# A change to a kernel

A Trainium2 kernel in Tile. Each change is traced through the code before it is run; then its result is given, and at the end why.

## The inputs

The reference program's inputs, by name, type and shape:

~~~text
L0_attn_x: float32 [32, 256, 128]
L0_attn_norm_gamma: float32 [128]
L0_attn_norm_beta: float32 [128]
L0_attn_in_w: float32 [128, 768]
L0_attn_in_b: float32 [768]
L0_attn_conv_w: float32 [256, 1, 3]
L0_attn_conv_b: float32 [256]
L0_attn_A_log: float32 [256, 64]
L0_attn_B_p: float32 [256, 64]
L0_attn_C_p: float32 [256, 64]
L0_attn_D_p: float32 [256]
L0_attn_out_w: float32 [256, 128]
L0_attn_out_b: float32 [128]
L0_ffn_gate_w: float32 [16, 128]
L0_ffn_Wg: float32 [16, 256, 128]
L0_ffn_Wu: float32 [16, 256, 128]
L0_ffn_Wd: float32 [16, 128, 256]
L0_ffn_Ws_g: float32 [256, 128]
L0_ffn_Ws_u: float32 [256, 128]
L0_ffn_Ws_d: float32 [128, 256]
L1_attn_qkv_w: float32 [128, 384]
L1_attn_qkv_b: float32 [384]
L1_attn_gate_w: float32 [128, 128]
L1_attn_gate_b: float32 [128]
L1_attn_ln_g: float32 [128]
L1_attn_ln_b: float32 [128]
L1_ffn_gate_w: float32 [128, 8]
L1_ffn_gate_b: float32 [8]
L1_ffn_w1: float32 [8, 128, 512]
L1_ffn_b1: float32 [8, 512]
L1_ffn_w2: float32 [8, 512, 128]
L1_ffn_b2: float32 [8, 128]
L1_ffn_ws1: float32 [128, 512]
L1_ffn_bs1: float32 [512]
L1_ffn_ws2: float32 [512, 128]
L1_ffn_bs2: float32 [128]
L2_attn_W_dq: float32 [128, 32]
L2_attn_W_uq: float32 [32, 128]
L2_attn_W_dkv: float32 [128, 32]
L2_attn_W_uk: float32 [32, 128]
L2_attn_W_uv: float32 [32, 128]
L2_attn_W_o: float32 [128, 128]
L2_ffn_base_W: float32 [128, 128]
L2_ffn_base_b: float32 [128]
L2_ffn_shared_A: float32 [16, 128]
L2_ffn_shared_B: float32 [128, 16]
L2_ffn_routed_A: float32 [6, 16, 128]
L2_ffn_routed_B: float32 [6, 128, 16]
L2_ffn_router_W: float32 [6, 128]
L2_ffn_router_b: float32 [6]
L3_attn_W_in: float32 [128, 128]
L3_attn_b_in: float32 [128]
L3_attn_W_out: float32 [128, 128]
L3_attn_b_out: float32 [128]
L3_attn_decay: float32 []
L3_attn_mix: float32 []
L3_ffn_in_proj_w: float32 [384, 128]
L3_ffn_in_proj_b: float32 [384]
L3_ffn_out_proj_w: float32 [128, 128]
L3_ffn_out_proj_b: float32 [128]
L3_ffn_ln1_g: float32 [128]
L3_ffn_ln1_b: float32 [128]
L3_ffn_ln2_g: float32 [128]
L3_ffn_ln2_b: float32 [128]
L3_ffn_w_group: float32 [128, 4]
L3_ffn_b_group: float32 [4]
L3_ffn_w_expert: float32 [4, 128, 2]
L3_ffn_b_expert: float32 [4, 2]
L3_ffn_w1: float32 [8, 128, 256]
L3_ffn_b1: float32 [8, 256]
L3_ffn_w2: float32 [8, 256, 128]
L3_ffn_b2: float32 [8, 128]
~~~

## The kernel

This version passes the check below. Parts that the changes do not touch are left out, as marked.

~~~python
from contextlib import ExitStack
import numpy as np
import concourse.bass as bass
import concourse.tile as tile
from concourse import mybir
# ... lines 6 to 11 stand in the diff
PSUM = bass.MemoryType.PSUM
DRAM = bass.MemoryType.DRAM
P = 128
NB, SEQ, D = 32, 256, 128
NT = NB * SEQ // P
NBLK = NT // 4
LN_EPS = 1e-5
NEG = -1e30
class Ctx:
    def __init__(self, tc, ins, es):
        self.tc, self.nc, self.ins = tc, tc.nc, ins
        nc = self.nc
        self.cp = es.enter_context(tc.tile_pool(name="persist", bufs=1))
        cp = self.cp
        self.x = cp.tile([P, NT, D], F32, name="x_sb")
        self.ident = cp.tile([P, P], F32, name="ident")
        make_identity(nc, self.ident)
        self.ones = cp.tile([1, P], F32, name="ones_row")
        nc.gpsimd.memset(self.ones, 1.0)
    def pool(self, es, name, bufs=1, space=None):
        kw = {} if space is None else {"space": space}
        return es.enter_context(self.tc.tile_pool(name=name, bufs=bufs, **kw))
    def load(self, pool, name, src=None, shape=None, eng=None):
        src = self.ins[name] if src is None else src
        t = pool.tile(list(shape or src.shape), F32, name=f"w_{name}")
# ... lines 37 to 42 left out
    def rsqrt(self, pool, v, tag):
        nc = self.nc
        shape = list(v.shape)
        r = pool.tile(shape, F32, name=f"r_{tag}")
        t = pool.tile(shape, F32, name=f"t_{tag}")
# ... lines 48 to 51 left out
        nc.vector.tensor_scalar(t, t, -0.5, 1.5, ALU.mult, ALU.add)
        nc.vector.tensor_mul(r, r, t)
        return r
    def ln_stats(self, pool, src, tag, double=False):
        nc = self.nc
        st = pool.tile([P, NT, 6], F32, name=f"st_{tag}")
        for j in range(NT):
            nc.vector.bn_stats(st[:, j, :], src[:, j, :])
        mean = pool.tile([P, NT], F32, name=f"mean_{tag}")
        dif = pool.tile([P, NT], F32, name=f"dif_{tag}")
        m2 = pool.tile([P, NT], F32, name=f"m2_{tag}")
        nc.vector.tensor_add(mean, st[:, :, 1], st[:, :, 4])
        nc.vector.tensor_scalar_mul(mean, mean, 0.5)
        nc.vector.tensor_sub(dif, st[:, :, 1], st[:, :, 4])
        nc.vector.tensor_mul(dif, dif, dif)
        nc.vector.tensor_add(m2, st[:, :, 2], st[:, :, 5])
        nc.vector.scalar_tensor_tensor(m2, dif, D / 4.0, m2, ALU.mult, ALU.add)
        ve = pool.tile([P, NT], F32, name=f"ve_{tag}")
        nc.vector.tensor_scalar(ve, m2, 1.0 / D, LN_EPS, ALU.mult, ALU.add)
        r = self.rsqrt(pool, ve, tag)
        if not double:
            return mean, r
        v2 = pool.tile([P, NT], F32, name=f"v2_{tag}")
        nc.vector.tensor_mul(v2, r, r)
        nc.vector.tensor_mul(v2, v2, m2)
        nc.vector.tensor_scalar(v2, v2, 1.0 / D, LN_EPS, ALU.mult, ALU.add)
        r2 = self.rsqrt(pool, v2, tag + "d")
        nc.vector.tensor_mul(r2, r2, r)
        return mean, r, r2
    def normed(self, out, j, mean, r, src=None):
        src = self.x if src is None else src
        self.nc.vector.tensor_scalar(
            out, src[:, j, :], mean[:, j : j + 1], r[:, j : j + 1], ALU.subtract, ALU.mult
        )
    def transpose4(self, ps, xn):
        for i in range(4):
            self.nc.tensor.transpose(ps[:, i * P : (i + 1) * P], xn[:, i, :], self.ident)
    def block_rows(self, pool, name, n):
        nc = self.nc
        m = pool.tile([P, n], F32, name=name)
        nc.vector.tensor_reduce(
            m, self.ident.rearrange("p (n k) -> p n k", n=n), axis=AX.X, op=ALU.add
        )
        return m
    def softmax(self, pool, out, lg):
        nc = self.nc
        n, k = lg.shape[1:]
        m = pool.tile([P, n], F32, name=f"sm_{n}")
        nc.vector.tensor_reduce(m, lg, axis=AX.X, op=ALU.max)
        nc.vector.tensor_sub(out, lg, m.unsqueeze(2).to_broadcast([P, n, k]))
        nc.scalar.activation(out, out, AF.Exp)
        nc.vector.tensor_reduce(m, out, axis=AX.X, op=ALU.add)
        nc.vector.reciprocal(m, m)
        nc.vector.tensor_mul(out, out, m.unsqueeze(2).to_broadcast([P, n, k]))
    def causal(self, pool, name="tri"):
# ... lines 107 to 109 left out
        nc.gpsimd.affine_select(
            out=m, in_=m, pattern=[[1, P]], compare_op=ALU.is_ge, fill=0.0, base=0,
            channel_multiplier=-1,
        )
        return m
    def top(self, pool, v, count):
        nc = self.nc
        n, k = v.shape[1:]
        beat = pool.tile([P, n, k, k], F32, name=f"beat{k}")
        nc.gpsimd.memset(beat, 0.0)
        for e in range(k):
            for lo, hi, op in ((0, e, ALU.is_gt), (e + 1, k, ALU.is_ge)):
                if lo < hi:
                    nc.vector.tensor_tensor(
                        beat[:, :, lo:hi, e], v[:, :, e : e + 1].to_broadcast([P, n, hi - lo]),
                        v[:, :, lo:hi], op,
                    )
        m = pool.tile([P, n, k], F32, name=f"top{k}")
        nc.vector.tensor_reduce(m, beat, axis=AX.X, op=ALU.add)
        nc.vector.tensor_scalar(m, m, count - 0.5, None, ALU.is_lt)
        return m
    def to_channels(self, dst, pp, wk, stats, affine=None):
        nc = self.nc
        for blk in range(NBLK):
            xn = wk.tile([P, 4, D], F32, name="xn")
            for i in range(4):
                self.normed(xn[:, i, :], 4 * blk + i, *stats)
            t = pp.tile([P, 512], F32, name="t")
            self.transpose4(t, xn)
            if affine is None:
                nc.scalar.copy(dst[:, blk, :], t)
            else:
                nc.scalar.activation(
                    dst[:, blk, :], t, AF.Identity, bias=affine[1], scale=affine[0]
                )
def l0_attn(K):
    nc, ins = K.nc, K.ins
    DI, NS, KW = 256, 64, 384
    GC = 4
    with ExitStack() as es:
        sp = K.pool(es, "a0", 1)
        wk = K.pool(es, "a0w", 2)
# ... lines 152 to 155 left out
        cols = K.load(sp, "a0_cols")
# ... lines 157 to 162 left out
        mean, r, r2 = K.ln_stats(sp, K.x, "a0", double=True)
# ... lines 164 to 173 left out
        nc.gpsimd.iota(
            tt, pattern=[[-1, SEQ]], base=SEQ - 1, channel_multiplier=0,
# ... lines 176 to 191 left out
        exps = impulse(0)
        with ExitStack() as ks:
# ... lines 194 to 210 left out
            for row, t in ((0, 0), (2, SEQ - 1)):
                nc.gpsimd.affine_select(
                    out=valid, in_=valid, pattern=[[1, SEQ]], compare_op=ALU.not_equal, fill=0.0,
                    base=-row * SEQ - t, channel_multiplier=SEQ,
                )
        with ExitStack() as ps:
            ps.enter_context(K.tc.issue_after(exps))
            pt = K.pool(ps, "a0pt", 2, PSUM)
            pu = K.pool(ps, "a0pu", 3, PSUM)
            for blk in range(NBLK):
                xn = wk.tile([P, 4, D], F32, name="xn")
# ... lines 222 to 233 left out
                for b in (2 * blk, 2 * blk + 1):
                    up = pu.tile([P, 2, DI], F32, name="up")
# ... lines 236 to 250 left out
        with ExitStack() as ps:
            tp = K.pool(ps, "a0tp", 4)
            py = K.pool(ps, "a0py", 3, PSUM)
            for g in range(DI // 8):
# ... lines 255 to 270 left out
                dst = u[:, g * 8 : g * 8 + 8].rearrange("p c h b -> p (c h b)")
# ... lines 272 to 324 left out
def l0_ffn(K):
# ... lines 326 to 328 left out
    with ExitStack() as es:
        sp = K.pool(es, "f0", 1)
        xn = sp.tile([P, NT, D], F32, name="xn")
# ... lines 332 to 337 left out
        mean, r = K.ln_stats(sp, K.x, "f0")
# ... lines 339 to 355 left out
        nc.gpsimd.iota(
            tok, pattern=[[P, 2]], base=0, channel_multiplier=1,
# ... lines 358 to 360 left out
        nc.gpsimd.iota(
            pos, pattern=[[1, SEQ]], base=0, channel_multiplier=0,
            allow_small_or_imprecise_dtypes=True,
        )
        with ExitStack() as ts:
            xp = K.pool(ts, "f0x", 1)
            wk = K.pool(ts, "f0w", 2)
            xnT = xp.tile([P, NBLK, 512], F32, name="xnT")
            sc = xp.tile([P, 2, NB, NE], F32, name="sc")
            with ExitStack() as ps:
                pt = K.pool(ps, "f0pt", 2, PSUM)
# ... lines 372 to 387 left out
            pt = K.pool(ts, "f0pt2", 1, PSUM)
# ... lines 389 to 514 left out
        with ExitStack() as ps:
            bw = K.pool(ps, "f0b", 2)
            pt = K.pool(ps, "f0bt", 2, PSUM)
# ... lines 518 to 521 left out
                put = bw.tile([P, 4, SEQ], F32, name="put")
# ... lines 523 to 540 left out
def l1_attn(K):
    nc, ins = K.nc, K.ins
    with ExitStack() as es:
        sp = K.pool(es, "a1", 1)
        wk = K.pool(es, "a1w", 3)
        w = K.load(sp, "a1_w")
        wq, wkk, wv, wg = (w[:, i * D : (i + 1) * D] for i in range(4))
        bv = K.load(sp, "a1_bv")
        cols = K.load(sp, "a1_cols")
        bq, bk, bg, gamma, beta = (cols[:, i : i + 1] for i in range(5))
        mean, _, r2 = K.ln_stats(sp, K.x, "a1", double=True)
        xnT = sp.tile([P, NBLK, 512], F32, name="xnT")
# ... lines 553 to 561 left out
        with ExitStack() as ps:
            pp = K.pool(ps, "a1pt", 2, PSUM)
# ... lines 564 to 573 left out
        with ExitStack() as ps:
            pq = K.pool(ps, "a1pq", 2, PSUM)
            pv = K.pool(ps, "a1pv", 2, PSUM)
            pa = K.pool(ps, "a1pa", 2, PSUM)
            po = K.pool(ps, "a1po", 2, PSUM)
            for blk in range(NBLK):
                qp = pq.tile([P, 512], F32, name="qp")
# ... lines 581 to 584 left out
                kb = kg[:, blk, :]
# ... lines 586 to 602 left out
                for b in range(2):
                    c = b * SEQ
                    at = pa.tile([P, 3, P], F32, name="at")
                    nc.tensor.matmul(
                        at[:, 0:2, :], k[:, c : c + P], q[:, c : c + SEQ], start=True, stop=True
                    )
                    nc.tensor.matmul(
                        at[:, 2, :], k[:, c + P : c + SEQ], q[:, c + P : c + SEQ],
                        start=True, stop=True,
                    )
                    a = wk.tile([P, 3, P], F32, name="a")
                    nc.vector.tensor_mul(a, at, mask)
                    o = po.tile([P, 2, D + 1], F32, name="o")
                    for h, tiles in ((0, ((0, 0),)), (1, ((1, 0), (2, 1)))):
                        for n, (i, sh) in enumerate(tiles):
                            nc.tensor.matmul(
                                o[:, h, :], a[:, i, :], v[:, 2 * b + sh, :],
                                start=n == 0, stop=n == len(tiles) - 1,
                            )
                    den = wk.tile([P, 2], F32, name="den")
                    nc.vector.tensor_scalar_add(den, o[:, :, D], 1e-6)
                    nc.vector.reciprocal(den, den)
                    for h in range(2):
                        xj = K.x[:, 4 * blk + 2 * b + h, :]
                        nc.vector.scalar_tensor_tensor(
                            xj, o[:, h, 0:D], den[:, h : h + 1], xj, ALU.mult, ALU.add
                        )
def l1_ffn(K):
# ... lines 631 to 633 left out
    with ExitStack() as es:
        sp = K.pool(es, "f1", 1)
# ... lines 636 to 646 left out
        mean, r = K.ln_stats(sp, K.x, "f1")
        xnT = sp.tile([P, NBLK, 512], F32, name="xnT")
        cmb = sp.tile([P, NT, NE + 1], F32, name="cmb")
        cmbT = sp.tile([NE + 1, NBLK, 512], F32, name="cmbT")
        nc.gpsimd.memset(cmb, 1.0)
        with ExitStack() as ps:
            wk = K.pool(ps, "f1w", 3)
            cp = K.pool(ps, "f1c", 1)
            pp = K.pool(ps, "f1pt", 2, PSUM)
            pl = K.pool(ps, "f1pl", 1, PSUM)
            K.to_channels(xnT, pp, wk, (mean, r))
            lp = pl.tile([P, NT, NE], F32, name="lp")
            nc.tensor.matmul(
                lp, K.ones, gate_b.unsqueeze(1).to_broadcast([1, NT, NE]), start=True, stop=False
            )
            for j in range(NT):
                nc.tensor.matmul(
                    lp[:, j, :], xnT[:, j // 4, j % 4 * P : (j % 4 + 1) * P], gate_w,
                    start=False, stop=j == NT - 1,
                )
            lg = cp.tile([P, NT, NE], F32, name="lg")
            nc.scalar.copy(lg, lp)
            top = K.top(cp, lg, 2)
            m = cp.tile([P, NT], F32, name="m")
            nc.vector.tensor_reduce(m, lg, axis=AX.X, op=ALU.max)
            nc.vector.tensor_sub(lg, lg, m.unsqueeze(2).to_broadcast([P, NT, NE]))
            nc.scalar.activation(lg, lg, AF.Exp)
            nc.vector.tensor_mul(lg, lg, top)
            nc.vector.tensor_reduce(m, lg, axis=AX.X, op=ALU.add)
            nc.vector.reciprocal(m, m)
            nc.vector.tensor_mul(
                cmb[:, :, 0:NE], lg, m.unsqueeze(2).to_broadcast([P, NT, NE])
            )
            for blk in range(NBLK):
                t = pp.tile([NE + 1, 512], F32, name="ct")
                for i in range(4):
                    nc.tensor.transpose(t[:, i * P : (i + 1) * P], cmb[:, 4 * blk + i, :], K.ident)
                nc.scalar.copy(cmbT[:, blk, :], t)
# ... lines 685 to 687 left out
        for e in range(NE + 1):
# ... lines 689 to 691 left out
            for blk in range(NBLK):
                h = hw.tile([P, FC, 512], F32, name="h")
                for c in range(FC):
                    hp = ph.tile([P, 512], F32, name="hp")
                    nc.tensor.matmul(
                        hp, w1[:, c * P : (c + 1) * P], xnT[:, blk, :], start=True, stop=True
                    )
                    nc.scalar.activation(
                        h[:, c, :], hp, AF.Gelu, bias=b1[:, e * FC + c : e * FC + c + 1]
# ... lines 701 to 704 left out
                        nc.tensor.matmul(
                            o[:, i, :], h[:, c, i * P : (i + 1) * P], w2[:, c, :],
                            start=c == 0, stop=c == FC - 1 and e < NE,
                        )
                    if e == NE:
                        nc.tensor.matmul(
                            o[:, i, :], cmbT[:, blk, i * P : (i + 1) * P], b2,
                            start=False, stop=True,
                        )
                if e == NE:
                    xb = K.x[:, 4 * blk : 4 * blk + 4, :]
                    nc.vector.tensor_add(xb, xb, o)
                    continue
                for i in range(4):
                    j = 4 * blk + i
                    nc.vector.scalar_tensor_tensor(
                        K.x[:, j, :], o[:, i, :], cmb[:, j, e : e + 1], K.x[:, j, :],
# ... lines 722 to 845 stand in the diff
                nc.tensor.transpose(t[:, g, :], o[:, g, h * P : (h + 1) * P], K.ident)
            heads = t.rearrange("p g (i c) -> p (g i) c", c=32)
            rec = wp.tile([P, HEADS], F32, name="rec")
            on = wp.tile([P, HEADS, HD], F32, name="on")
            nc.vector.reciprocal(rec, heads[:, :, ONE])
# ... lines 851 to 861 stand in the diff
                t, K.ones, bo.unsqueeze(1).to_broadcast([1, 2, P]), start=True, stop=False
            )
        for h in range(2):
            nc.tensor.matmul(
                t[:, h, :], oT[:, h * P : (h + 1) * P], wo,
                start=bo is None, stop=bo is None or h == 1,
# ... lines 868 to 914 stand in the diff
    NR = R * (NE + 1)
    with ExitStack() as es:
        sp = K.pool(es, "f2", 1)
        wk = K.pool(es, "f2w", 3)
        base = K.load(sp, "f2_base")
        down = K.load(sp, "f2_down")
        up = K.load(sp, "f2_up")
        rw = K.load(sp, "f2_router_w")
        rb = K.load(sp, "f2_router_b")
        mean, r = K.ln_stats(sp, K.x, "f2")
        xnT = sp.tile([P, NBLK, 512], F32, name="xnT")
        gate = sp.tile([P, NT, NE], F32, name="gate")
        with ExitStack() as ps:
            pp = K.pool(ps, "f2pt", 2, PSUM)
            pl = K.pool(ps, "f2pl", 1, PSUM)
            K.to_channels(xnT, pp, wk, (mean, r))
            lg = pl.tile([P, NT, NE], F32, name="lg")
            nc.tensor.matmul(
                lg, K.ones, rb.unsqueeze(1).to_broadcast([1, NT, NE]), start=True, stop=False
            )
            for j in range(NT):
                nc.tensor.matmul(
                    lg[:, j, :], xnT[:, j // 4, j % 4 * P : (j % 4 + 1) * P], rw,
                    start=False, stop=j == NT - 1,
                )
            K.softmax(sp, gate, lg)
        top = K.top(sp, gate, 2)
        nc.vector.tensor_mul(gate, gate, top)
        den = sp.tile([P, NT], F32, name="den")
        nc.vector.tensor_reduce(den, gate, axis=AX.X, op=ALU.add)
        nc.vector.tensor_scalar_add(den, den, 1e-6)
        nc.vector.reciprocal(den, den)
        nc.vector.tensor_mul(gate, gate, den.unsqueeze(2).to_broadcast([P, NT, NE]))
# ... lines 948 to 950 left out
        with ExitStack() as ps:
            ph = K.pool(ps, "f2ph", 2, PSUM)
            pp = K.pool(ps, "f2pp", 2, PSUM)
            po = K.pool(ps, "f2po", 2, PSUM)
            for blk in range(NBLK):
                hp = ph.tile([P, 4, NR], F32, name="hp")
                for i in range(4):
                    nc.tensor.matmul(
                        hp[:, i, :], xnT[:, blk, i * P : (i + 1) * P], down, start=True, stop=True
                    )
                h = hs[blk % 2]
                nc.scalar.copy(h[:, :, 0:R], hp[:, :, 0:R])
                g = gate[:, 4 * blk : 4 * blk + 4, :].unsqueeze(3).to_broadcast([P, 4, NE, R])
                nc.vector.tensor_mul(
                    h[:, :, R:NR].rearrange("p i (e r) -> p i e r", r=R),
                    hp[:, :, R:NR].rearrange("p i (e r) -> p i e r", r=R), g,
                )
                t = pp.tile([NR + 1, 512], F32, name="t")
                for i in range(4):
                    nc.tensor.transpose(t[:, i * P : (i + 1) * P], h[:, i, :], K.ident)
                hT = wk.tile([NR + 1, 512], F32, name="hT")
                nc.scalar.copy(hT, t)
                o = po.tile([P, 4, D], F32, name="o")
                for i in range(4):
                    s = slice(i * P, (i + 1) * P)
                    nc.tensor.matmul(o[:, i, :], xnT[:, blk, s], base, start=True, stop=False)
                    nc.tensor.matmul(o[:, i, :], hT[:, s], up, start=False, stop=True)
                xb = K.x[:, 4 * blk : 4 * blk + 4, :]
                nc.vector.tensor_add(xb, xb, o)
def l3_attn(K):
    nc, ins = K.nc, K.ins
    with ExitStack() as es:
        sp = K.pool(es, "a3", 1)
        wk = K.pool(es, "a3w", 3)
# ... lines 985 to 989 left out
        mean, r = K.ln_stats(sp, K.x, "a3")
# ... lines 991 to 993 left out
        nc.vector.tensor_scalar(rest, dm[:, 1:2], -1.0, 1.0, ALU.mult, ALU.add)
        nc.vector.tensor_scalar(w_now, w_in, dm[:, 1:2], None, ALU.mult)
        nc.vector.tensor_scalar(w_old, w_in, rest, None, ALU.mult)
        decay = sp.tile([P, SEQ], F32, name="decay")
        nc.vector.tensor_copy(decay, dm[:, 0:1].to_broadcast([P, SEQ]))
        xnT = [sp.tile([P, 2, SEQ + 1], F32, name=f"xnT{i}") for i in range(3)]
        for t in xnT:
            nc.gpsimd.memset(t[:, :, 0:1], 0.0)
        pp = K.pool(es, "a3pt", 2, PSUM)
        ph = K.pool(es, "a3ph", 2, PSUM)
        po = K.pool(es, "a3po", 2, PSUM)
        for blk in range(NBLK):
            xn = wk.tile([P, 4, D], F32, name="xn")
            for i in range(4):
                K.normed(xn[:, i, :], 4 * blk + i, mean, r)
            t = pp.tile([P, 512], F32, name="t")
            K.transpose4(t, xn)
            xt = xnT[blk % 3]
            nc.scalar.copy(xt[:, :, 1 : SEQ + 1], t.rearrange("p (b s) -> p b s", b=2))
            hp = ph.tile([P, 512], F32, name="hp")
            nc.tensor.matmul(hp, w_now, xt[:, :, 1 : SEQ + 1], start=True, stop=False)
            nc.tensor.matmul(hp, w_old, xt[:, :, 0:SEQ], start=False, stop=True)
            h = wk.tile([P, 2, SEQ], F32, name="h")
            nc.scalar.activation(h.rearrange("p b s -> p (b s)"), hp, AF.Relu, bias=b_in)
            st = wk.tile([P, 2, SEQ], F32, name="st")
            for b in range(2):
                nc.vector.tensor_tensor_scan(
                    st[:, b, :], decay, h[:, b, :], 0.0, ALU.mult, ALU.add
                )
            o = po.tile([P, 4, D], F32, name="o")
            nc.tensor.matmul(
                o, K.ones, b_out.unsqueeze(1).to_broadcast([1, 4, D]), start=True, stop=False
            )
            for i in range(4):
                nc.tensor.matmul(
                    o[:, i, :], st[:, i // 2, i % 2 * P : (i % 2 + 1) * P], w_out,
                    start=False, stop=i == 3,
                )
            xb = K.x[:, 4 * blk : 4 * blk + 4, :]
            nc.vector.tensor_add(xb, xb, o)
def l3_ffn(K):
    nc, ins = K.nc, K.ins
    NG, NE, F = 4, 8, 256
    FC = F // P
# ... lines 1038 to 1047 stand in the diff
                K.transpose4(t, y[:, 4 * blk : 4 * blk + 4, :])
# ... lines 1049 to 1065 stand in the diff
                K.load(ew, "f3_w1", ins["f3_w1"][e]),
                K.load(ew, "f3_w2", ins["f3_w2"][e].rearrange("(c p) d -> p c d", p=P), [P, FC, D]),
            )
        nxt = expert(0)
        ln = K.load_bcast(sp, "f3_ln", 4 * D).rearrange("p (n d) -> p n d", n=4)
        gate_w = K.load(sp, "f3_gate_w")
        gate_b = K.load(sp, "f3_gate_b")
        b1 = K.load(sp, "f3_b1")
        b2 = K.load(sp, "f3_b2")
        def affine(t, i):
            n = t.shape[1]
            nc.gpsimd.tensor_mul(t, t, ln[:, i : i + 1, :].to_broadcast([P, n, D]))
            nc.gpsimd.tensor_add(t, t, ln[:, i + 1 : i + 2, :].to_broadcast([P, n, D]))
        cmb = sp.tile([P, NT, NE], F32, name="cmb")
        with ExitStack() as ps:
            gp = K.pool(ps, "f3g", 1)
            pp = K.pool(ps, "f3pg", 2, PSUM)
            pl = K.pool(ps, "f3pl", 1, PSUM)
            mean, r = K.ln_stats(gp, y, "f3a")
            for blk in range(NBLK):
                for j in range(4 * blk, 4 * blk + 4):
                    K.normed(y[:, j, :], j, mean, r, src=y)
                affine(y[:, 4 * blk : 4 * blk + 4, :], 0)
            channels(pp)
            n = NT // 2
            bank = pl.tile([P, 2, 512], F32, name="ge")
            ge = bank[:, :, 0 : n * (NG + NE)].rearrange("p h (n e) -> p h n e", n=n)
            for h in range(2):
                nc.tensor.matmul(
                    ge[:, h], K.ones, gate_b.unsqueeze(1).to_broadcast([1, n, NG + NE]),
                    start=True, stop=False,
                )
                for j in range(n):
                    t = h * n + j
                    nc.tensor.matmul(
                        ge[:, h, j, :], xnT[:, t // 4, t % 4 * P : (t % 4 + 1) * P], gate_w,
                        start=False, stop=j == n - 1,
                    )
            lg = gp.tile([P, NT, NG], F32, name="lg")
            le = gp.tile([P, NT, NE], F32, name="le")
            for h in range(2):
                nc.scalar.copy(lg[:, h * n : (h + 1) * n, :], ge[:, h, :, 0:NG])
                nc.scalar.copy(le[:, h * n : (h + 1) * n, :], ge[:, h, :, NG:])
# ... lines 1109 to 1111 left out
            nc.vector.tensor_mul(lg, lg, K.top(gp, lg, 1))
            nc.vector.tensor_mul(le2, le2, K.top(gp, le2, 1))
            nc.vector.tensor_mul(
                cmb.rearrange("p n (g e) -> p (n g) e", e=2), le2,
                lg.rearrange("p n g -> p (n g)").unsqueeze(2).to_broadcast([P, NT * NG, 2]),
# ... lines 1117 to 1119 left out
            for blk in range(NBLK):
                t = pp.tile([NE, 512], F32, name="ct")
                for i in range(4):
                    nc.tensor.transpose(t[:, i * P : (i + 1) * P], cmb[:, 4 * blk + i, :], K.ident)
                cT = cw.tile([NE, 512], F32, name="cT")
                nc.scalar.copy(cT, t)
# ... lines 1126 to 1132 left out
        with ExitStack() as ps:
# ... lines 1134 to 1136 left out
            for e in range(NE):
# ... lines 1138 to 1140 left out
                for blk in range(NBLK):
                    h = hw.tile([P, FC, 512], F32, name="h")
                    for c in range(FC):
                        hp = ph.tile([P, 512], F32, name="hp")
                        nc.tensor.matmul(
                            hp, w1[:, c * P : (c + 1) * P], xnT[:, blk, :], start=True, stop=True
                        )
                        nc.scalar.activation(
                            h[:, c, :], hp, AF.Relu, bias=b1[:, e * FC + c : e * FC + c + 1]
# ... lines 1150 to 1157 left out
                    for i in range(4):
                        j = 4 * blk + i
                        nc.vector.scalar_tensor_tensor(
                            y[:, j, :], o[:, i, :], cmb[:, j, e : e + 1], y[:, j, :],
                            ALU.mult, ALU.add,
                        )
        mean, r = K.ln_stats(sp, y, "f3b")
        for blk in range(NBLK):
            yb = y[:, 4 * blk : 4 * blk + 4, :]
            xb = K.x[:, 4 * blk : 4 * blk + 4, :]
            for j in range(4 * blk, 4 * blk + 4):
                K.normed(y[:, j, :], j, mean, r, src=y)
# ... lines 1170 to 1172 left out
def build(tc, ins, out, stages=None):
    with ExitStack() as es:
        K = Ctx(tc, ins, es)
# ... lines 1176 to 1181 left out
        for f in STAGES if stages is None else stages:
            f(K)
        dst = out.rearrange("(j p) d -> p j d", p=P)
        for i in range(8):
            (nc.sync if i % 2 == 0 else nc.scalar).dma_start(
                dst[:, i * 8 : i * 8 + 8, :], K.x[:, i * 8 : i * 8 + 8, :]
            )
def layout(i):
    def col(*vs):
        return np.ascontiguousarray(
            np.concatenate([np.asarray(v).reshape(-1, P).T for v in vs], axis=1)
        )
    def row(v):
        return np.asarray(v).reshape(1, -1)
    L = {"x": np.asarray(i["L0_attn_x"]).reshape(NB * SEQ, D)}
    a = {k[8:]: np.asarray(v) for k, v in i.items() if k.startswith("L0_attn_")}
    L["a0_in_w"] = a["in_w"]
    L["a0_in_bu"] = row(a["in_b"][:256])
    L["a0_cols"] = col(a["norm_gamma"], a["norm_beta"], a["in_b"][256:], a["D_p"])
    L["a0_conv_w"] = a["conv_w"][:, 0, :].T
    L["a0_conv_b"] = row(a["conv_b"])
    L["a0_A"], L["a0_B"], L["a0_C"] = a["A_log"], a["B_p"], a["C_p"]
    L["a0_out_w"], L["a0_out_b"] = a["out_w"], row(a["out_b"])
    a = {k[7:]: np.asarray(v) for k, v in i.items() if k.startswith("L0_ffn_")}
    L["f0_gate_w"] = a["gate_w"].T
    L["f0_wsg"], L["f0_wsu"], L["f0_wsd"] = a["Ws_g"].T, a["Ws_u"].T, a["Ws_d"].T
    for n in ("wg", "wu", "wd"):
        L["f0_" + n] = a[n.capitalize()].transpose(0, 2, 1)
    a = {k[8:]: np.asarray(v) for k, v in i.items() if k.startswith("L1_attn_")}
    L["a1_w"] = np.concatenate([a["qkv_w"], a["gate_w"]], axis=1)
    L["a1_cols"] = col(a["qkv_b"][:256], a["gate_b"], a["ln_g"], a["ln_b"])
    L["a1_bv"] = row(a["qkv_b"][256:])
    a = {k[7:]: np.asarray(v) for k, v in i.items() if k.startswith("L1_ffn_")}
    L["f1_gate_w"], L["f1_gate_b"] = a["gate_w"], row(a["gate_b"])
    L["f1_w1"] = np.concatenate([a["w1"], a["ws1"][None]])
# ... lines 1217 to 1230 stand in the diff
    L["f2_down"] = np.concatenate([a["shared_A"], a["routed_A"].reshape(-1, D)]).T
    L["f2_up"] = np.concatenate(
        [a["shared_B"].T, a["routed_B"].transpose(0, 2, 1).reshape(-1, D), row(a["base_b"])]
    )
    L["f2_router_w"], L["f2_router_b"] = a["router_W"].T, row(a["router_b"])
    a = {k[8:]: np.asarray(v) for k, v in i.items() if k.startswith("L3_attn_")}
    L["a3_w_in"], L["a3_w_out"] = a["W_in"].T, a["W_out"].T
    L["a3_b_in"], L["a3_b_out"] = col(a["b_in"]), row(a["b_out"])
    L["a3_dm"] = row(np.stack([a["decay"], a["mix"]]))
# ... lines 1240 to 1248 stand in the diff
        [a["w_group"], a["w_expert"].transpose(1, 0, 2).reshape(D, -1)], axis=1
    )
    L["f3_gate_b"] = row(np.concatenate([a["b_group"], a["b_expert"].reshape(-1)]))
    L["f3_w1"], L["f3_b1"] = a["w1"], col(a["b1"])
    L["f3_w2"], L["f3_b2"] = a["w2"], a["b2"]
    return {k: np.ascontiguousarray(v) for k, v in L.items()}
def kernel(**inputs):
    import concourse.bacc as bacc
    from concourse.bass_utils import run_bass_kernel_spmd
    nc = bacc.Bacc("TRN2", target_bir_lowering=False, num_devices=1)
    arrays = layout(inputs)
    ins = {
        n: nc.dram_tensor(f"in_{n}", a.shape, mybir.dt.from_np(a.dtype), kind="ExternalInput").ap()
        for n, a in arrays.items()
    }
    out = nc.dram_tensor("out_0", (NB * SEQ, D), F32, kind="ExternalOutput").ap()
    with tile.TileContext(nc) as tc:
        build(tc, ins, out)
    r = run_bass_kernel_spmd(nc, [{f"in_{n}": a for n, a in arrays.items()}], core_ids=[0])
    return r.results[0]["out_0"].reshape(NB, SEQ, D)
~~~

## The check

Each version is built for the chip and then run in the instruction-level simulator with its race detector on. The run must end, and the outputs must be finite and agree with the reference within bounds. A version can fail by a data race, a semaphore race, a deadlock, NaN or inf, wrong values, a read of memory that it has not written, or a refusal by the build. The simulator fills memory that was never written with NaN and refuses most reads of bytes that still belong to an earlier tile. Tile gives a tile its slot at its first write; tiles of one tag take their slots in the order in which the code first writes them, while other ready work may be reordered; a deadlock over slots is found when the kernel is built. The race detector takes semaphore waits and drains, with what follows from them, as order. Queue order serves between TensorE's matmuls and transposes, except in the row-tile case below; on another engine it does not order a compute instruction's write after an earlier compute instruction's read, whatever the distance. It also counts as data races, when nothing orders them, two engines on one PSUM bank and 32-partition quadrant, reads included; two matmuls from different row tiles of one tiling mode into one bank and quadrant; and two Pool instructions in which different Q7 cores both read or both write the same 16 partitions, the cores being counted from each operand's start partition. A wait on an engine's compute instruction covers its earlier compute instructions. Most reads of SBUF or PSUM bytes last written under another tensor's name are refused, padding included.

## Change 1, to the kernel above

~~~diff
--- before.py
+++ after.py
@@ -6,6 +6,7 @@
 from concourse.masks import make_identity
 F32 = mybir.dt.float32
 BF16 = mybir.dt.bfloat16
+F32R = mybir.dt.float32r
 AF = mybir.ActivationFunctionType
 ALU = mybir.AluOpType
 AX = mybir.AxisListType
@@ -722,124 +723,173 @@
                         ALU.mult, ALU.add,
                     )
 HEADS, HD = 16, 8
+PAIRS = HEADS // 2
 ONE = HD
-def attention(K, es, tag, xnT, wq, wk, wv, qb, kb, bv, wo, bo, dst, causal):
+LEAD = 12
+RING = 4
+def attention(K, es, tag, rows, wq, wk, wv, qb, kb, bv, wo, bo, dst, causal):
     nc = K.nc
     sp = K.pool(es, tag + "s", 1)
-    qp = K.pool(es, tag + "q", 2)
-    wp = K.pool(es, tag + "w", 3)
-    tp = K.pool(es, tag + "t", 10)
-    ps = K.pool(es, tag + "ps", 3, PSUM)
+    xp = K.pool(es, tag + "x", 2)
+    hp = K.pool(es, tag + "h", 2)
+    qk = K.pool(es, tag + "qk", RING)
+    wp = K.pool(es, tag + "w", 2)
+    ep = K.pool(es, tag + "e", 4)
+    dp = K.pool(es, tag + "d", 3, DRAM)
+    ps = K.pool(es, tag + "ps", 2, PSUM)
     pt = K.pool(es, tag + "pt", 2, PSUM)
     pa = K.pool(es, tag + "pa", 1, PSUM)
-    pm = K.pool(es, tag + "pm", 2, PSUM)
-    val = [sp.tile([P, 2, HEADS, 32], F32, name=f"val{i}") for i in range(2)]
+    pm = K.pool(es, tag + "pm", 1, PSUM)
+    val = [sp.tile([P, 2, HEADS, 32], F32, name=f"val{i}") for i in range(RING)]
     for v in val:
         nc.gpsimd.memset(v, 0.0)
         nc.gpsimd.memset(v[:, :, :, ONE : ONE + 1], 1.0)
-    tiles = [(0, 0), (1, 0), (1, 1)] if causal else [(0, 0), (0, 1), (1, 0), (1, 1)]
-    used = len(tiles) * P
+    keys = [sp.tile([P, PAIRS, SEQ], F32R, name=f"k{i}") for i in range(RING)]
+    for k in keys:
+        for j in range(2):
+            nc.gpsimd.memset(k[64 * j + 32 : 64 * j + 34].bitcast(F32), 1.0)
+    nh = 3 if causal else 4
+    used = nh * P
     spans = [(0, P), (P, used)] if causal else [(0, SEQ), (SEQ, used)]
-    turned = sorted(tiles, key=lambda t: (t[1], t[0]))
+    hide = {}
     if causal:
         eye = sp.tile([P, P], BF16, name="eye")
         nc.vector.tensor_copy(eye, K.ident)
-        hide = sp.tile([P, used], BF16, name="hide")
-        nc.gpsimd.memset(hide, 0.0)
-        for n, (h, kh) in enumerate(tiles):
-            if h == kh:
-                t = hide[:, n * P : (n + 1) * P]
-                nc.gpsimd.affine_select(
-                    out=t, in_=t, pattern=[[-1, P]], compare_op=ALU.is_ge, fill=NEG, base=0,
-                    channel_multiplier=1,
-                )
-    q_of, k_of, out_of, exps, turns = {}, {}, {}, {}, {}
-    def project(blk):
-        q = qp.tile([P, 4, 512], F32, name="q")
-        k = qp.tile([P, 4, 512], F32, name="k")
-        for g in range(4):
-            for w, bias, y in ((wq, qb, q), (wk, kb, k)):
-                t = pm.tile([P, 512], F32, name="m")
-                nc.tensor.matmul(
-                    t, w[:, g * P : (g + 1) * P], xnT[:, blk, :], start=True, stop=True
-                )
-                if bias is not None:
-                    nc.vector.tensor_scalar_add(y[:, g, :], t, bias[:, g : g + 1])
-                elif y is q:
-                    nc.scalar.copy(y[:, g, :], t)
-                else:
-                    nc.vector.tensor_copy(y[:, g, :], t)
-        q_of[blk], k_of[blk] = q, k
-    def project_v(b):
+        for name, sign in (("q", 1), ("k", -1)):
+            hide[name] = sp.tile([P, 2, P], BF16, name=f"hide{name}")
+            nc.gpsimd.memset(hide[name], 0.0)
+            nc.gpsimd.affine_select(
+                out=hide[name], in_=hide[name], pattern=[[0, 2], [-sign, P]],
+                compare_op=ALU.is_ge, fill=NEG, base=0, channel_multiplier=sign,
+            )
+    def cover(t, name):
+        nc.tensor.matmul(
+            t.rearrange("p (n q) -> p n q", n=3)[:, 0:3:2, :], eye, hide[name],
+            start=False, stop=True,
+        )
+    q_of, tops, exps, out_of = {}, {}, {}, {}
+    def prepare(b):
+        x = rows(b)
+        t = pm.tile([P, SEQ], F32, name="m")
+        for h in range(2):
+            nc.tensor.transpose(t[:, h * P : (h + 1) * P], x[:, h, :], K.ident)
+        xT = xp.tile([P, SEQ], F32, name="xT")
+        nc.scalar.copy(xT, t)
+        q_of[b] = qk.tile([P, PAIRS, SEQ], F32R, name="q")
+        t = pm.tile([P, 2, SEQ], F32, name="m")
+        for i, (w, bias, to) in enumerate(((wq, qb, q_of[b]), (wk, kb, keys[b % RING]))):
+            nc.tensor.matmul(t[:, i, :], w, xT, start=True, stop=True)
+            half = [hp.tile([P, SEQ], F32R, name=f"half{n}") for n in range(2)]
+            hi, lo = half
+            if bias is None:
+                nc.scalar.copy(hi, t[:, i, :])
+                nc.vector.tensor_sub(lo, t[:, i, :], hi.bitcast(F32))
+            else:
+                nc.scalar.activation(hi, t[:, i, :], AF.Identity, bias=bias)
+                nc.vector.scalar_tensor_tensor(
+                    lo, t[:, i, :], bias, hi.bitcast(F32), ALU.add, ALU.subtract
+                )
+            d = dp.tile([2, 2, P, SEQ], F32, name=f"d{i}")
+            for n in range(2):
+                nc.sync.dma_start(
+                    (d[n] if i == 0 else d[:, n]).rearrange("r p s -> p r s"),
+                    half[n].bitcast(F32).unsqueeze(1).to_broadcast([P, 2, SEQ]),
+                )
+            d = d.rearrange("m n (c j p) s -> j (m n c) p s", j=2, p=PAIRS)
+            for j in range(2):
+                nc.sync.dma_start(to[64 * j : 64 * j + 4 * HD].bitcast(F32), d[j])
         t = pm.tile([P, 2, P], F32, name="m")
         if bv is not None:
             nc.tensor.matmul(
                 t, K.ones, bv.unsqueeze(1).to_broadcast([1, 2, P]), start=True, stop=False
             )
         for h in range(2):
-            o = b % 2 * SEQ + h * P
             nc.tensor.matmul(
-                t[:, h, :], xnT[:, b // 2, o : o + P], wv,
+                t[:, h, :], xT[:, h * P : (h + 1) * P], wv,
                 start=bv is None, stop=bv is None or h == 1,
             )
-        nc.vector.tensor_copy(
-            val[b % 2][:, :, :, 0:HD], t.rearrange("p h (n c) -> p h n c", c=HD)
+        nc.scalar.copy(val[b % RING][:, :, :, 0:HD], t.rearrange("p h (n c) -> p h n c", c=HD))
+    def maxima(b, p):
+        q, k = q_of[b], keys[b % RING]
+        if p == 0:
+            tops[b] = wp.tile([P, 3 if causal else 2, 2, PAIRS], F32, name="top")
+        s = ps.tile([P, 2, 512], F32, name="s")
+        for h, (lo, hi) in enumerate(spans):
+            for j in range(2):
+                r = slice(64 * j, 64 * j + 4 * HD)
+                nc.tensor.matmul(
+                    s[:, j, lo:hi], q[r, p, h * P : (h + 1) * P], k[r, p, 0 : hi - lo],
+                    start=h == 0, stop=not causal and h == 1,
+                )
+        if causal:
+            for j in range(2):
+                cover(s[:, j, 0:used], "q")
+        n = 3 if causal else 2
+        nc.vector.tensor_reduce(
+            tops[b][:, :, :, p].rearrange("q h j -> q j h"),
+            s[:, :, 0:used].rearrange("q j (h k) -> q j h k", h=n), axis=AX.X, op=ALU.max,
+            negate=True,
         )
-    def scores(b, n):
-        g, r, o = n // 4, 32 * (n % 4), b % 2 * SEQ
-        q, k = q_of[b // 2][r : r + HD, g], k_of[b // 2][r : r + HD, g]
-        s = ps.tile([P, used], F32, name="s")
+    def lower(b):
+        top = tops.pop(b)
         if causal:
-            nc.tensor.matmul(s, eye, hide, start=True, stop=False)
-        for h, (lo, hi) in enumerate(spans):
-            nc.tensor.matmul(
-                s[:, lo:hi], q[:, o + h * P : o + (h + 1) * P], k[:, o : o + hi - lo],
-                start=not causal, stop=not causal or h == 1,
-            )
-        top = wp.tile([P, 2], F32, name="top")
-        if causal:
-            for h, (lo, hi) in enumerate(spans):
-                nc.vector.tensor_reduce(
-                    top[:, h : h + 1], s[:, lo:hi], axis=AX.X, op=ALU.max, negate=True
-                )
-        else:
-            nc.vector.tensor_reduce(
-                top, s.rearrange("p (h k) -> p h k", h=2), axis=AX.X, op=ALU.max, negate=True
-            )
-        e = wp.tile([P, used], F32, name="e")
-        for h, (lo, hi) in enumerate(spans):
-            nc.scalar.activation(e[:, lo:hi], s[:, lo:hi], AF.Exp, bias=top[:, h : h + 1])
-        exps[b, n] = e
-    def turn(b, n):
-        e = exps.pop((b, n))
-        t = pt.tile([P, used], F32, name="t")
-        for to, tile_ in enumerate(turned):
-            at = tiles.index(tile_)
+            nc.vector.tensor_tensor(top[:, 1], top[:, 1], top[:, 2], ALU.min)
+        cut = wp.tile([P, 2, 2, HEADS], F32, name="cut")
+        high = wp.tile([P, 2, HEADS], F32R, name="high")
+        top = top[:, 0:2].rearrange("q h j p -> q h (j p)")
+        nc.vector.tensor_copy(high, top)
+        nc.vector.tensor_copy(cut[:, :, 0, :], high.bitcast(F32))
+        nc.vector.tensor_sub(cut[:, :, 1, :], top, high.bitcast(F32))
+        t = pm.tile([2 * HEADS, 2, P], F32, name="m")
+        for h in range(2):
             nc.tensor.transpose(
-                t[:, to * P : (to + 1) * P], e[:, at * P : (at + 1) * P], K.ident
-            )
-        y = tp.tile([P, used], F32, name="eT")
-        if n % 4 == 3:
-            nc.scalar.copy(y, t)
-        else:
-            nc.vector.tensor_copy(y, t)
-        turns[n % 4] = y
+                t[:, h, :], cut[:, h].rearrange("q i n -> q (i n)"), K.ident
+            )
+        row = wp.tile([2 * HEADS, SEQ], F32R, name="row")
+        nc.vector.tensor_copy(row, t.rearrange("n h q -> n (h q)"))
+        for i in range(2):
+            for j in range(2):
+                r = i * HEADS + j * PAIRS
+                at = 64 * j + 4 * HD + i
+                nc.sync.dma_start(
+                    q_of[b][at : at + 1].bitcast(F32),
+                    row[r : r + PAIRS].bitcast(F32),
+                )
+    def weights(b, p):
+        q, k = q_of[b], keys[b % RING]
+        e = ep.tile([P, 2, used], F32, name="e")
+        for j in range(2):
+            r = slice(64 * j, 64 * j + 4 * HD + 2)
+            t = pt.tile([P, used], F32, name="t")
+            for kh in range(2):
+                late = kh * P if causal else 0
+                nc.tensor.matmul(
+                    t[:, kh * SEQ : kh * SEQ + SEQ - late], k[r, p, kh * P : (kh + 1) * P],
+                    q[r, p, late:SEQ], start=kh == 0, stop=not causal and kh == 1,
+                )
+            if causal:
+                cover(t, "k")
+            nc.scalar.activation(e[:, j, :], t, AF.Exp)
+        exps[p % 4] = e
     def values(b, g):
         if g == 0:
-            out_of[b] = qp.tile([P, 4, SEQ], F32, name="out")
-        o = pa.tile([P, SEQ], F32, name="o")
+            out_of[b] = xp.tile([P, 4, SEQ], F32, name="out")
+        if g % 2 == 0:
+            out_of[b, 0] = pa.tile([P, 2, SEQ], F32, name="o")
+        o = out_of[b, 0][:, g % 2]
         for kh in range(2):
             late = kh * P if causal else 0
             for i in range(4):
                 nc.tensor.matmul(
-                    o[32 * i : 32 * i + 32, late:SEQ], val[b % 2][:, kh, 4 * g + i, :],
-                    turns[i][:, kh * SEQ : kh * SEQ + SEQ - late],
+                    o[32 * i : 32 * i + 32, late:SEQ], val[b % RING][:, kh, 4 * g + i, :],
+                    exps[(2 * g + i // 2) % 4][:, i % 2, kh * SEQ : kh * SEQ + SEQ - late],
                     start=kh == 0, stop=kh == 1, tile_position=(0, 32 * i),
                 )
-        nc.scalar.copy(out_of[b][:, g, :], o)
+        if g % 2:
+            nc.scalar.copy(out_of[b][:, g - 1 : g + 1, :], out_of.pop((b, 0)))
     def finish(b):
         o = out_of.pop(b)
-        t2 = pm.tile([P, SEQ], F32, name="m")
+        oT = wp.tile([P, SEQ], F32, name="oT")
         for h in range(2):
             t = pm.tile([P, 4, P], F32, name="m")
             for g in range(4):
@@ -851,11 +901,9 @@
             nc.vector.tensor_mul(
                 on, heads[:, :, 0:HD], rec.unsqueeze(2).to_broadcast([P, HEADS, HD])
             )
-            nc.tensor.transpose(
-                t2[:, h * P : (h + 1) * P], on.rearrange("p n c -> p (n c)"), K.ident
-            )
-        oT = wp.tile([P, SEQ], F32, name="oT")
-        nc.scalar.copy(oT, t2)
+            t2 = pm.tile([P, P], F32, name="m")
+            nc.tensor.transpose(t2, on.rearrange("p n c -> p (n c)"), K.ident)
+            nc.scalar.copy(oT[:, h * P : (h + 1) * P], t2)
         t = pm.tile([P, 2, P], F32, name="m")
         if bo is not None:
             nc.tensor.matmul(
@@ -868,47 +916,62 @@
             )
         y = dst[:, 2 * b : 2 * b + 2, :]
         nc.vector.tensor_add(y, y, t)
-    total = NB * HEADS
-    project(0)
-    project_v(0)
-    for t in range(total + 3):
-        b, n = divmod(t, HEADS)
-        if t < total:
-            scores(b, n)
-        if 0 <= t - 2 < total and (t - 2) % 4 == 3:
-            values((t - 2) // HEADS, (t - 2) % HEADS // 4)
-        if 0 <= t - 1 < total:
-            turn((t - 1) // HEADS, (t - 1) % HEADS)
-        if n == 4 and b:
-            finish(b - 1)
-        if n == 12 and b + 1 < NB:
-            project_v(b + 1)
-            if b % 2:
-                project(b // 2 + 1)
+    total = NB * PAIRS
+    prepare(0)
+    prepare(1)
+    prepare(2)
+    prepare(3)
+    for t in range(-LEAD, total + 3):
+        a = t + LEAD
+        if a < total:
+            maxima(a // PAIRS, a % PAIRS)
+            if a % PAIRS == PAIRS - 1:
+                lower(a // PAIRS)
+        if 0 <= t < total:
+            weights(t // PAIRS, t % PAIRS)
+        v = t - 2
+        if 0 <= v < total and v % 2:
+            values(v // PAIRS, v % PAIRS // 2)
+            if v % PAIRS == PAIRS - 1 and v // PAIRS + RING < NB:
+                prepare(v // PAIRS + RING)
+        f = t - 4
+        if f >= 0 and f % PAIRS == PAIRS - 1:
+            finish(f // PAIRS)
     finish(NB - 1)
 def l2_attn(K):
     nc, ins = K.nc, K.ins
     DC = 32
     with ExitStack() as es:
         sp = K.pool(es, "a2", 1)
+        xw = K.pool(es, "a2x", 2)
         wo = K.load(sp, "a2_wo")
-        wq = sp.tile([P, 4 * P], F32, name="wq")
-        wk = sp.tile([P, 4 * P], F32, name="wk")
-        wv = sp.tile([P, P], F32, name="wv")
-        xnT = sp.tile([P, NBLK, 512], F32, name="xnT")
+        w = sp.tile([P, 3, P], F32, name="wqkv")
         mean, r = K.ln_stats(sp, K.x, "a2")
         with ExitStack() as ps:
-            wp = K.pool(ps, "a2w", 2)
-            pp = K.pool(ps, "a2p", 2, PSUM)
+            wp = K.pool(ps, "a2w", 1)
+            pp = K.pool(ps, "a2p", 1, PSUM)
             up = K.load(wp, "a2_up")
             down = K.load(wp, "a2_down", ins["a2_down"].rearrange("n r d -> r n d"), [DC, 2, D])
-            for w, i, c in ((wq, 0, 0), (wk, 1, 4 * P), (wv, 1, 8 * P)):
-                n = w.shape[1]
-                t = pp.tile([P, n], F32, name="t")
-                nc.tensor.matmul(t, down[:, i, :], up[:, c : c + n], start=True, stop=True)
-                nc.vector.tensor_scalar_mul(w, t, HD**-0.5 if w is wq else 1.0)
-            K.to_channels(xnT, pp, wp, (mean, r))
-        attention(K, es, "a2", xnT, wq, wk, wv, None, None, None, wo, None, K.x, True)
+            t = pp.tile([P, 3, P], F32, name="t")
+            for n, i in ((0, 0), (1, 1), (2, 1)):
+                nc.tensor.matmul(
+                    t[:, n, :], down[:, i, :], up[:, n * P : (n + 1) * P], start=True, stop=True
+                )
+            nc.vector.tensor_scalar_mul(w[:, 0, :], t[:, 0, :], HD**-0.5)
+            nc.vector.tensor_copy(w[:, 1:3, :], t[:, 1:3, :])
+        def rows(b):
+            xn = xw.tile([P, 2, D], F32, name="xn")
+            for i in range(2):
+                j = 2 * b + i
+                nc.gpsimd.tensor_scalar(
+                    xn[:, i, :], K.x[:, j, :], mean[:, j : j + 1], r[:, j : j + 1],
+                    ALU.subtract, ALU.mult,
+                )
+            return xn
+        attention(
+            K, es, "a2", rows, w[:, 0, :], w[:, 1, :], w[:, 2, :], None, None, None, wo, None,
+            K.x, True,
+        )
 def l2_ffn(K):
     nc, ins = K.nc, K.ins
     NE, R = 6, 16
@@ -1038,10 +1101,6 @@
     with ExitStack() as es:
         sp = K.pool(es, "f3", 1)
         y = sp.tile([P, NT, D], F32, name="y")
-        mean, r = K.ln_stats(sp, K.x, "f3")
-        for j in range(NT):
-            K.normed(y[:, j, :], j, mean, r)
-        xnT = sp.tile([P, NBLK, 512], F32, name="xnT")
         def channels(pp):
             for blk in range(NBLK):
                 t = pp.tile([P, 512], F32, name="t")
@@ -1049,17 +1108,25 @@
                 nc.scalar.copy(xnT[:, blk, :], t)
         with ExitStack() as ps:
             wp = K.pool(ps, "f3w", 1)
+            mean, r = K.ln_stats(wp, K.x, "f3")
+            def rows(b):
+                for j in (2 * b, 2 * b + 1):
+                    nc.gpsimd.tensor_scalar(
+                        y[:, j, :], K.x[:, j, :], mean[:, j : j + 1], r[:, j : j + 1],
+                        ALU.subtract, ALU.mult,
+                    )
+                return y[:, 2 * b : 2 * b + 2, :]
             qkv = K.load(wp, "f3_qkv")
-            wq, wk, wv = qkv[:, 0 : 4 * P], qkv[:, 4 * P : 8 * P], qkv[:, 8 * P :]
+            wq, wk, wv = qkv[:, 0:P], qkv[:, P : 2 * P], qkv[:, 2 * P :]
             wo = K.load(wp, "f3_wo")
             cols = K.load(wp, "f3_cols")
             bv, bo = K.load(wp, "f3_bv"), K.load(wp, "f3_bo")
-            qb, kb = cols[:, 0:4], cols[:, 4:8]
+            qb, kb = cols[:, 0:1], cols[:, 1:2]
             nc.vector.tensor_scalar_mul(wq, wq, HD**-0.5)
             nc.vector.tensor_scalar_mul(qb, qb, HD**-0.5)
-            with ExitStack() as pt:
-                channels(K.pool(pt, "f3pt", 2, PSUM))
-            attention(K, ps, "f3", xnT, wq, wk, wv, qb, kb, bv, wo, bo, y, False)
+            attention(K, ps, "f3", rows, wq, wk, wv, qb, kb, bv, wo, bo, y, False)
+        sp = K.pool(es, "f3m", 1)
+        xnT = sp.tile([P, NBLK, 512], F32, name="xnT")
         ew = K.pool(es, "f3e", 2)
         def expert(e):
             return (
@@ -1217,14 +1284,13 @@
     L["f1_w2"] = np.concatenate([a["w2"], a["ws2"][None]])
     L["f1_b1"] = col(a["b1"], a["bs1"])
     L["f1_b2"] = np.concatenate([a["b2"], row(a["bs2"])])
-    def padded(w):
+    def paired(w):
         w = np.asarray(w)
-        p = np.zeros((w.shape[0], HEADS, 32), w.dtype)
-        p[:, :, :HD] = w.reshape(-1, HEADS, HD)
-        return p.reshape(w.shape[0], HEADS * 32)
+        w = w.reshape(w.shape[0], PAIRS, 2, HD).transpose(0, 3, 2, 1)
+        return w.reshape(w.shape[0], HEADS * HD)
     a = {k[8:]: np.asarray(v) for k, v in i.items() if k.startswith("L2_attn_")}
     L["a2_down"] = np.stack([a["W_dq"].T, a["W_dkv"].T])
-    L["a2_up"] = np.concatenate([padded(a["W_uq"]), padded(a["W_uk"]), a["W_uv"]], axis=1)
+    L["a2_up"] = np.concatenate([paired(a["W_uq"]), paired(a["W_uk"]), a["W_uv"]], axis=1)
     L["a2_wo"] = a["W_o"]
     a = {k[7:]: np.asarray(v) for k, v in i.items() if k.startswith("L2_ffn_")}
     L["f2_base"] = a["base_W"].T
@@ -1240,9 +1306,9 @@
     a = {k[7:]: np.asarray(v) for k, v in i.items() if k.startswith("L3_ffn_")}
     w, b = a["in_proj_w"].T, row(a["in_proj_b"])
     L["f3_qkv"] = np.concatenate(
-        [padded(w[:, :D]), padded(w[:, D : 2 * D]), w[:, 2 * D :]], axis=1
+        [paired(w[:, :D]), paired(w[:, D : 2 * D]), w[:, 2 * D :]], axis=1
     )
-    L["f3_cols"] = col(padded(b[:, :D]), padded(b[:, D : 2 * D]))
+    L["f3_cols"] = col(paired(b[:, :D]), paired(b[:, D : 2 * D]))
     L["f3_bv"], L["f3_wo"], L["f3_bo"] = b[:, 2 * D :], a["out_proj_w"].T, row(a["out_proj_b"])
     L["f3_ln"] = row(np.stack([a["ln1_g"], a["ln1_b"], a["ln2_g"], a["ln2_b"]]))
     L["f3_gate_w"] = np.concatenate(
~~~

### Trace

1. The diff, hunk by hunk.
- Hunk 1: adds `F32R`.
- Hunk 2: rewrites `attention`. New pools `x`, `h`, `qk` (4), `e` (4), DRAM `d` (3); PSUM `ps` 2, `pt` 2, `pa` 1, `pm` 1. New `keys`, `hideq`/`hidek`, `cover`, `prepare`, `maxima`, `lower`, `weights`. `values` pairs two groups in one `o`.
- Hunk 3: `finish` takes one `t2` per `h` under tag `m`.
- Hunk 4: new driver loop, `LEAD` 12, `RING` 4, trailing `finish(NB - 1)` kept; `l2_attn` builds `wqkv` and a GpSimd `rows`.
- Hunks 5 and 6: `l3_ffn` normalises in `rows`; `xnT` moves to pool `f3m`; 128-wide `wq`, `wk`.
- Hunks 7 and 8: `padded` becomes `paired`.

2. PSUM space. `s` [P,2,512] fp32 is 4 KiB, 2 banks, times 2 slots is 4 banks. `t` is at most 512 fp32: 2 banks. `o` [P,2,256] is 1 bank. The largest `m` ([P,2,SEQ], [P,4,P]) is 2 KiB: 1 bank. Total 8 of 8. `a2p` closes before `attention`, and the `f3pt` pool is gone, so it fits.

3. SBUF in `l3_ffn`, KiB per partition: `x_sb` 32, `y` 32, `val` 4×4, `keys` 4×8, `q` 4×8, `e` 4×4, `out` 2×4, `xT` 2, halves about 4, `w` pool about 6, weights and stats about 8. That is near 190 of about 208, outside the 5 KiB margin.

4. Does `pm` with one slot deadlock? In `prepare` the first `m` is read by the `xT` copy, the second by `hi`/`lo`, the third by the `val` copy; each reader needs only earlier tiles. In `finish`, `on` is made from `t` before `t2` is written, so `t` releases first. The old long-lived `t2` is removed. No cycle.

5. Ring of `q`. `prepare(b+4)` comes at v = 8b+7, t = 8b+9; the last `weights(b, 7)` is at t = 8b+7. `maxima(b+4, 0)` is at a = 8b+32, t = 8b+20, after its `prepare`. `lower(b)` is at a = 8b+7, t = 8b−5, before `weights(b, 0)` at t = 8b. `val[b % RING]` is overwritten after `values(b, 3)` in the same trip. The order holds.

6. Ring of `e`. At trip t, `weights` writes `exps[t % 4]`; `values` with odd v = t−2 reads p = v−1 and v, i.e. tiles from trips t−3 and t−2. Live tiles are t−3..t, four slots. The new tile reuses that of trip t−4, read at trip t−1 or t−2 in the code. Index `(2g + i//2) % 4`, `i % 2` matches head 4g+i = 2p+j.

7. Layout. `paired` orders columns (c, j, p). For q, `d[m, n]` holds half m; for k, half n. Rows (m n c) give 32 partitions: hi·hi, hi·lo, lo·hi, lo·lo. All of `d` is written by two DMAs before the read. Rows 32, 33, 96, 97 of `keys` are memset to 1 from start partitions 32 and 96; the same rows of `q` come from `lower` before `weights` reads `64j : 64j+34`. `row` index i·16 + j·8 + p matches `r = i * HEADS + j * PAIRS`. Both DMA sides are bitcast to F32, so no cast lands on the sync queue, which the Trainium skill page "DMA: Bandwidth & Descriptors" reserves for GpSimd. Whether the build accepts F32R matmul operands filled through an F32 bitcast, the Trainium skill does not say; this stays open.

8. Row tiles and banks. In `maxima`, j = 0 (rows 0..31) writes bank 0 of `s`, j = 1 (rows 64..95) bank 1. In `weights` each j takes its own `t`; with 2 slots j = 0 and j = 1 alternate, and a reuse waits on the Exp read. With h = 1, `start=False` lands on columns whose bits the h = 0 start cleared, so it overwrites; `cover` then adds on columns 0:128 and 256:384, the diagonal blocks. `hideq` keeps partition − column ≥ 0 (q ≥ k), `hidek` keeps column − partition ≥ 0. The masks are right.

9. `values`. Group g+1 starts in the bank of group g; its start clears bits only, per the Trainium skill page "PSUM — Partial Sum Buffer", and group g is complete by then. The copy reads after both. In `prepare`, ScalarE and VectorE read `t[:, i, :]` in one bank, but `lo` needs `hi`, and Tile orders the i = 1 matmul against both readers of the tile.

10. The driver's end. `total` = 32·8 = 256, so t runs −12..258. `finish` is called when f = t−4 ≥ 0 and f % 8 == 7: t = 11 gives `finish(0)`, after `values(0, 3)` at t = 9; t = 131 gives `finish(15)`; t = 251 gives f = 247, `finish(30)`. Is `finish(31)` also reached in the loop, so that the trailing `finish(NB - 1)` pops `out_of` twice? It needs f = 255, t = 259, beyond 258. It runs once, after `values(31, 3)` at t = 257. `out` has 2 slots: `out_of[b+1]` begins at t = 8b+11, written at t = 8b+13, after `finish(b)` at 8b+11.

11. `l3_ffn`. `rows(b)` writes `y[:, 2b:2b+2]` before `finish(b)` adds to it; all 32 are prepared (0..3, then b+4 < 32). `channels` resolves the later `xnT`. In `l2_attn`, `rows(b)` reads `K.x` tiles 2b, 2b+1 before `finish(b)` changes them. The GpSimd operands all start at partition 0, so each core keeps its partitions.

12. Pool writes on `keys`. `memset(k[32:34])` and `memset(k[96:98])` count cores from their start partitions, so core 0 writes partitions 32..33 and then 96..97; those 16-partition groups differ. The four `keys` memsets with the same j use the same core on the same group. The `val` memsets start at partition 0 and use core 2 for 32..47 and core 6 for 96..111, against core 0 in the `keys` memsets. They are different tiles, with no data dependency for Tile to order. The check counts two Pool instructions in which different cores write the same 16 partitions. The last `val` memset is directly followed by `memset(k[32:34])` on the Pool queue, and no printed line puts a wait between them. `hide` memsets and `rows` follow likewise with core 2 on 32..47.

13. Weighing. Slots, banks, indices and the loop ends close. Two suspicions remain: the F32R operands (step 7), resting on unknown builder behaviour, and the Pool pair of step 12, which follows from the printed lines unless Tile adds an order by itself. The forecast is a data race at the `keys` memsets, with a pass or a build refusal as alternatives.

Verdict before the run: it fails with a data race (chance of passing: 40 in 100).

### Result

The version passed the check. It also gave the right result on a Trainium2 chip.

## Why change 1 passed

A near version was refused by the build:

~~~text
ValueError: I-12270: neuron-cc cannot compile the DMA traced at kernel.py:849. Its destination access pattern on q_12066 is [[256, 8], [1, 256]] ([step, count] in elements, after Bass reshaped it to match the other side), starting at element 65536. Dim 0 has a step of 256, but dim 0 on SB visits partitions, which are 2048 elements apart in this tensor. To stay inside one partition, make that partition dim 0 with a count of 1 and put the steps in later dims, for example tile[p : p + 1, :].rearrange("o (a b) -> o a b", b=...). To visit several partitions, step a multiple of 2048 elements, or issue one DMA for each step of dim 0.
[cut]
~~~

From that version to this one (the hunks that bear on the fault; 5 others are left out):

~~~diff
--- before.py
+++ after.py
@@ -848,5 +853,5 @@
                 at = 64 * j + 4 * HD + i
                 nc.sync.dma_start(
-                    q_of[b][at : at + 1].bitcast(F32).rearrange("o p s -> (o p) s"),
+                    q_of[b][at : at + 1].bitcast(F32),
                     row[r : r + PAIRS].bitcast(F32),
                 )
~~~

The tightest place is the DMA in `lower` that folds 8 source partitions, `row[r : r + PAIRS]`, into one partition of `q`. A row of `q` ([P, PAIRS, SEQ]) holds 8·256 = 2048 elements. The destination `q_of[b][at : at + 1].bitcast(F32)` keeps that partition as dim 0 with count 1, and the 8 steps of 256 stay in later dims.

The near version appended `.rearrange("o p s -> (o p) s")`, which merges the partition with the pair index. That gives the message's `[[256, 8], [1, 256]]`: a step of 256 on dim 0, where partitions are 2048 apart. The start 65536 = 32·2048 is partition 32, so `at` = 32, the DMA with i = 0, j = 0.

The rule comes from the message: dim 0 on SBUF visits partitions and must step a multiple of the row. The Trainium skill page "DMA: Bandwidth & Descriptors" agrees that a DMA takes the partition from dim 0 only.

The `keys` memsets, counted from partitions 32 and 96, raised no race. The hazard of two cores on one 16-partition group is real on trn2; what orders them is not printed. The F32R operands were accepted by the build.

The trace in hindsight. Step 12 went wrong in what it drew from a true remark, "no printed line puts a wait between them". It assumed that an unprinted wait is a missing wait. The printed kernel contains no semaphore wait or increment at all, because Tile generates them, so that absence showed nothing. "Directly followed" also took code order for queue order, although ready work may be reordered. Step 13 conceded "unless Tile adds an order by itself" and still forecast a data race, resting the verdict on unknown builder behaviour. The core counts of step 12 are right; the race is not in this version's run.

Step 7 reached the DMA in `lower` but checked only `r` and the cast. It never tested that dim 0 of `q_of[b][at : at + 1]` is one partition, which the slice shows. Its open F32R question is closed by the build. The slot, bank and loop counts of steps 2 to 6 and 10 recount correctly.

To carry over. When a change adds a DMA that moves several partitions into one SBUF partition, write out the SBUF access pattern and check that dim 0 is that partition with count 1, or steps whole rows. In a Tile kernel, the lack of a printed wait between two Pool instructions is not by itself evidence of a race.
